# A change to a kernel

A Trainium2 kernel in raw Bass. Each change is traced through the code before it is run; then its result is given, and at the end why.

## The inputs

From the reference program:

~~~python
kernel_name = 'mk_vit_tower_cls_d1_tok_img512_r4_f48026'
~~~

The reference program's inputs, by name, type and shape:

~~~text
x: float32 [8, 512, 64, 2]
cls_tok: float32 [1, 1, 128]
L0_tok_w1: float32 [64, 8]
L0_tok_w2: float32 [64, 8]
L0_tok_w3: float32 [64, 64]
L0_tok_w4: float32 [64, 8]
L0_tok_w5: float32 [64, 8]
L0_tok_w6: float32 [64, 64]
L0_tok_w7: float32 [64, 8]
L0_tok_w8: float32 [64, 8]
L0_tok_w9: float32 [64, 64]
L0_tok_w10: float32 [64, 8]
L0_tok_w11: float32 [64, 8]
L0_tok_w12: float32 [64, 64]
L0_tok_alpha: float32 [1]
L0_tok_gamma: float32 [1]
L0_attn_Wq: float32 [128, 512]
L0_attn_Wk: float32 [128, 512]
L0_attn_rel_content_bias: float32 [1, 8, 1, 64]
L0_ffn_Wr: float32 [128, 8]
L0_ffn_br: float32 [8]
L0_ffn_W1: float32 [8, 128, 512]
L0_ffn_b1: float32 [8, 512]
L0_ffn_W2: float32 [8, 512, 128]
L0_ffn_b2: float32 [8, 128]
~~~

## The kernel

This version passes the check below. Parts that the changes do not touch are left out, as marked.

~~~python
from contextlib import ExitStack
import numpy as np
import concourse.bass as bass
from concourse import mybir
B, L, C = 8, 512, 64
D = 2 * C
DQ = C // 8
ATT = 4
H, DK = 8, 64
DV = D // H
EX, F = 8, 512
P = 128
LT = L // P
# ... lines 14 to 20 left out
AX_X = mybir.AxisListType.X
ROWS = 32
SHIFT = 3 * DQ
VW = C + 2
C_ID, C_SEL, C_HALF, C_IOTA = 0, P, 3 * P, 4 * P
C_MQ, C_MK, C_ONE, C_NHALF = C_IOTA + EX, C_IOTA + EX + 1, C_IOTA + EX + 2, C_IOTA + EX + 3
C_HOT = C_NHALF + 1
C_W = C_HOT + EX * B
# ... lines 29 to 46 left out
        c[e, C_HOT + e * B:C_HOT + (e + 1) * B] = 1.0
    return c
# ... lines 49 to 65 stand in the diff
        if s[0] in ELEMENT_KINDS:
            out.append(s)
            waiting.append(s)
            if len(waiting) > lag:
                out.append(("use", waiting.pop(0)))
            continue
        needs = {"norm": ("exp",), "mix": ("tanh",), "fin": ("relu",)}.get(s[0], ())
        while any(w[0] in needs for w in waiting):
# ... lines 74 to 90 stand in the diff
            return ctx.enter_context(nc.sbuf_tensor(name, shape, dt))
        def sem(name):
            return ctx.enter_context(nc.semaphore(name))
        con = sb("con", [P, C_W])
        wqk = sb("wqk", [P, 2 * P])
# ... lines 96 to 106 left out
        clsr = sb("clsr", [B, D])
        clsx = sb("clsx", [B, D])
# ... lines 109 to 114 left out
        cc = sb("cc", [P, 24])
        xin = sb("xin", [P, L])
        trnd = sb("trnd", [P, L], F32R)
        kz = sb("kz", [P, ATT, L], F32R)
        qs = sb("qs", [P, L], F32R)
        v1h, v1l = sb("v1h", [P, LT * ATT, VW], F32R), sb("v1l", [P, LT * ATT, VW], F32R)
        nm = sb("nm", [P, LT, P])
# ... lines 122 to 124 left out
        h1, h2 = sb("h1", [P, LT, D]), sb("h2", [P, LT, D])
        x = sb("x", [P, LT, D])
        xT = sb("xT", [P, L])
# ... lines 128 to 132 left out
        tk, tq = sb("tk", [P, L]), sb("tq", [P, L])
        sm = sb("sm", [P, 192])
        mx8 = sb("mx8", [P, LT, 8])
        ix8 = sb("ix8", [P, LT, 8], U32)
        rt = sb("rt", [P, 4, LT, EX])
        cwT = sb("cwT", [EX, L])
        mo = sb("mo", [P, 4, L])
# ... lines 140 to 145 left out
        W = ctx.enter_context(nc.psum_tensor("W", [P, 4, L], F32))
        AC = ctx.enter_context(nc.psum_tensor("AC", [P, 2, L], F32))
        M = ctx.enter_context(nc.psum_tensor("M", [P, L], F32))
        Y = ctx.enter_context(nc.psum_tensor("Y", [P, L], F32))
        ident = con[:, C_ID:C_ID + P]
# ... lines 151 to 153 left out
        hc = x[0:B, 2, :]
# ... lines 155 to 159 left out
        wts_in = [sem(f"wts_in{i}") for i in range(4)]
        wts_hi = sem("wts_hi")
        wts_lo = sem("wts_lo")
        pool_set = sem("pool_set")
        setup_pe, setup_dve, setup_act = sem("setup_pe"), sem("setup_dve"), sem("setup_act")
        xin_ready = sem("xin_ready")
        w_ready = sem("w_ready")
        w_read = [sem("w_read0"), sem("w_read1")]
        m_ready = sem("m_ready")
        m_read = sem("m_read")
# ... lines 170 to 175 stand in the diff
        var_ready = sem("var_ready")
        rstd_ready = sem("rstd_ready")
        x_ready = sem("x_ready")
# ... lines 179 to 183 left out
        logits_ready = sem("logits_ready")
        ex_ready = sem("ex_ready")
        cw_ready = sem("cw_ready")
# ... lines 187 to 195 left out
        tail_pe, tail_act, tail_pool, tail_done = sem("tail_pe"), sem("tail_act"), sem("tail_pool"), sem("tail_done")
        tail_dve, tail_z, tail_t, tail_x = sem("tail_dve"), sem("tail_z"), sem("tail_t"), sem("tail_x")
        tail_dve_l, tail_dve_w, tail_cols = sem("tail_dve_l"), sem("tail_dve_w"), sem("tail_cols")
        credit = [(prod_ready, 2), (acc_added, 2), (out_ready, 1), (fin_ready, 1), (out_done, 16)]
        def wait(eng, s, n, per, k):
            k += sum(c for t, c in credit if t is s)
            if isinstance(n, int):
                if n * per + k > 0:
# ... lines 204 to 212 stand in the diff
            at, k = {}, 0
            for s in steps:
                if takes.get(s[0], 0):
# ... lines 216 to 229 stand in the diff
                return self.e_at[step] % 2
            def wait_full(self, eng, step, j=0):
                wait(eng, w_ready, self.full, NW, self.w0 + self.w_at[step] + j + 1)
            def wait_read(self, eng, step, j=0, before=0):
                k = self.w0 + self.w_at[step] + j
# ... lines 235 to 249 stand in the diff
        nhalf = con[:, C_NHALF:C_NHALF + 1]
        m32 = e[:, 0, :].rearrange("p (h d) -> p h d", h=H)
# ... lines 252 to 254 left out
        def _(sp):
            sp.sem_inc(out_done, 16)
            for dst, src in SMALL:
                sp.dma_start(dst[:], A[src]).then_inc(consts_in, 16)
            sp.dma_start(xin[:], A["xT"][0]).then_inc(xin_ready, 16)
            for c in range(2 * EX):
                if c >= 4:
                    sp.wait_ge(wts_lo, c - 3)
                src = A["w1"][:, c, :] if c < EX else A["w2"][:, c - EX, :]
# ... lines 264 to 277 stand in the diff
                        wait(sp, cwd_done, m, 16, 16)
                        apart(sp)
                        wait(sp, prod_ready, m, EX, ex - 1)
                        sp.dma_start(cwb[:, ex % 2, :], cwd[ex:ex + 1, :].partition_broadcast(P)
                                     ).then_inc(cwb_ready[ex % 2], 16)
                    if s[0] == "fin":
                        wait(sp, out_ready, m, 1, 1)
                        if isinstance(m, int):
                            dst = A["out"][m, 1:L + 1, :].rearrange("(t p) d -> p t d", p=P)
# ... lines 287 to 293 stand in the diff
                                wait(sp, cwb_ready[k], m, 8 * EX, 8 * EX)
                        sp.dma_start(cwd, cwT[:]).then_inc(cwd_done, 16)
            rounds(sp, body)
            sp.wait_ge(tail_dve, 1)
            sp.dma_start(A["out"][:, 0, :], x[0:B, 3, :]).then_inc(tail_done, 16)
# ... lines 299 to 302 left out
        def _(pool):
# ... lines 304 to 313 left out
            def split_weights(c):
                pool.wait_ge(wts_hi, c + 1)
                hi, lo = (w1h, w1l) if c < EX else (w2h, w2l)
                g.tensor_tensor(lo[:, c % EX, :], mo[:, c % 4, :], hi[:, c % EX, :], ALU.subtract).then_inc(wts_lo, 1)
            def rstd(n, k):
                wait(pool, var_ready, n, 2, k + 1)
                g.tensor_tensor(sm[:, S_RS:S_RS + LT], sm[:, S_VE:S_VE + LT], nhalf.to_broadcast([P, LT]),
                                ALU.pow).then_inc(rstd_ready, 1)
            def values(n):
# ... lines 323 to 326 left out
                for lo in range(2):
                    for t in range(LT):
                        xv = x[:, t, :].rearrange("p (k q d) -> p k q d", k=2, q=4)
                        v = vz[:, t, :, :].rearrange("p (k q) c -> p k (q c)", k=2)
                        for q in range(4):
                            at = q * P + q * 2 * DV
# ... lines 333 to 338 left out
                        ins.then_inc(vz_ready, 1)
                    else:
# ... lines 341 to 353 stand in the diff
                    if s[0] == "use" and s[1][0] == "relu" and s[1][1] % 2 == 1:
                        ex = s[1][1] // 2
                        wait(pool, prod_ready, r.m, EX, ex + 1)
                        if ex == 0:
                            wait(pool, fin_ready, r.m, 1, 0)
                            apart(pool)
                            g.tensor_copy(acc[:], prod[:, 0, :]).then_inc(acc_added, 1)
                        else:
                            wait(pool, acc_added, r.m, EX, ex)
                            g.tensor_tensor(acc[:], acc[:], prod[:, ex % 2, :], ALU.add).then_inc(acc_added, 1)
# ... lines 364 to 367 left out
        def _(act):
# ... lines 369 to 371 left out
            def split_weights(c):
                act.wait_ge(wts_in[c % 4], 16 * (c // 4 + 1))
                a.copy((w1h if c < EX else w2h)[:, c % EX, :], mo[:, c % 4, :]).then_inc(wts_hi, 1)
            def elements(r, s):
# ... lines 376 to 388 left out
                else:
                    for k in range(2):
                        a.activation(dst[:, k, :], src[:, k, :], ACT.Relu, bias=b1T[:, 2 * i + k:2 * i + k + 1])
                    r.wait_e(act, parts_used, s, 2)
                    for k in range(2):
# ... lines 394 to 409 stand in the diff
                        r.wait_e(act, parts_used, s[1])
# ... lines 411 to 434 stand in the diff
                        h = s[1]
# ... lines 436 to 455 stand in the diff
            act.wait_ge(tail_dve_w, 1)
# ... lines 457 to 463 left out
        def _(dve):
# ... lines 465 to 467 left out
            links = [0]
            def link(ins, n=0, per=0):
# ... lines 470 to 477 stand in the diff
                apart(dve)
                for t in range(tiles):
                    ins = v.bn_aggr(mv[0:rows, 2 * t:2 * t + 2], bn[0:rows, 6 * t:6 * t + 6])
# ... lines 481 to 501 stand in the diff
                link(ins, n, per)
                apart(dve)
                for t in range(T):
# ... lines 505 to 520 stand in the diff
                                      float(DK) ** -0.5, None, ALU.mult)
            v.tensor_copy(u[:], Y[:, 0:H])
# ... lines 523 to 543 left out
            setup_links = links[0]
            def split(r, s):
# ... lines 546 to 548 left out
                if s[0] == "tanh":
                    v.tensor_copy(eh[:, es, :], e[:, es, :]).then_inc(hi_ready, 1)
# ... lines 551 to 561 stand in the diff
                        ex = s[1][1] // 2
# ... lines 563 to 565 left out
                        v.scalar_tensor_tensor(prod[:, ex % 2, :], Y[:], b2T[:, ex:ex + 1], cwb[:, ex % 2, :],
                                               ALU.add, ALU.mult).then_inc(prod_ready, 1)
                    elif s[0] == "fin":
                        wait(dve, fin_ready, m, 1, 1)
                        wait(dve, out_done, m, 16, 0)
                        v.tensor_tensor(outs[:].rearrange("p t d -> p (t d)"), Y[:],
# ... lines 572 to 589 stand in the diff
                        t, pair = divmod(s[1], 2)
# ... lines 591 to 595 left out
                    elif s[0] == "shift":
                        lastmax = ("max", N_MAX - 1)
# ... lines 598 to 606 stand in the diff
                        o = W[:, :, 0:ATT * (C + 1)].rearrange("p t (s k c) -> p t s k c", s=2, k=2)
                        den = sm[:, S_DEN:S_DEN + 16].rearrange("p (t s k) -> p t s k", s=2, k=2)
# ... lines 609 to 614 left out
                        ins = v.tensor_tensor(hv, o[:, :, :, 1, 0:C], den[:, :, :, 1:2].to_broadcast([P, LT, 2, C]),
                                              ALU.mult)
# ... lines 617 to 637 stand in the diff
                        links[0] += 1
                        wait(dve, chain, n, per, links[0])
                        dst = colc[:, n:n + 1] if isinstance(n, int) else colc[:, bass.ds(n, 1)]
                        v.tensor_scalar(dst, sm[:, S_ST:S_ST + 1], sm[:, S_SX:S_SX + 1], None, ALU.add)
                    elif s[0] == "g":
# ... lines 643 to 647 left out
                        v.tensor_tensor(gl[:, h % 2, :], gf[:], gh[:, h % 2, :], ALU.subtract).then_inc(g_ready, 1)
                    elif s[0] == "mix":
                        wait(dve, m_ready, n, NM, MU["mix"])
                        if m is not None:
                            wait(dve, out_ready, m, 1, 1)
# ... lines 653 to 691 stand in the diff
            link(v.tensor_copy(gf[:, 0:EX * FB * B], AC[:, 0, 0:EX * FB * B]))
            link(v.tensor_copy(gh[:, 0, 0:EX * FB * B], gf[:, 0:EX * FB * B]))
            v.tensor_tensor(gl[:, 0, 0:EX * FB * B], gf[:, 0:EX * FB * B], gh[:, 0, 0:EX * FB * B], ALU.subtract
                            ).then_inc(tail_x, 1)
# ... lines 696 to 698 left out
        def _(pe):
            mm, tr = nc.tensor.matmul, nc.tensor.transpose
# ... lines 701 to 728 left out
            def tile(t):
                return slice(t * P, (t + 1) * P)
            def use(r, s):
                kind, i = s
                es = r.eslot(s)
                r.wait_e(pe, parts_ready, s)
# ... lines 735 to 741 stand in the diff
                                    (eh[:, es, el_], el[:, es, el_]), half == 0 and k == 0, half == 1 and k == 1)
                elif kind == "tanh":
                    h, half = divmod(i, 2)
                    if h % 4 == 0 and half == 0:
                        wait(pe, ac_read[h // 4], r.n, 3, 2)
# ... lines 747 to 752 left out
                else:
# ... lines 754 to 757 left out
                    for k in range(2):
                        f, el_ = tile(2 * half + k), slice(k * L, (k + 1) * L)
                        ins = three(Y[:], (w2h[:, ex, f], w2l[:, ex, f]), (eh[:, es, el_], el[:, es, el_]),
# ... lines 761 to 767 stand in the diff
                        use(r, i)
                        continue
                    if kind in W_KINDS:
# ... lines 771 to 780 stand in the diff
                            ins = mm(W[:, 2 * r.slot(s, 1) + t // 2, c0:c0 + ATT * C], xin[:, tile(t)], wv[:],
                                     start=True, stop=True)
                        ins.then_inc(w_ready, 1)
                    elif kind == "max":
# ... lines 785 to 804 stand in the diff
                        ins.then_inc(w_ready, 1)
                    elif kind == "norm":
                        r.wait_read(pe, s, 1, before=1)
                        for k in range(2):
                            wait(pe, ac_read[k], n, 3, 2)
                        for t in range(LT):
                            for at in range(ATT):
                                ins = tr(W[:, t, at * (C + 1):(at + 1) * (C + 1)], ot[0:C + 1, at, tile(t)],
# ... lines 813 to 826 stand in the diff
                        if i == 0:
                            wait(pe, xp_ready, n, 1, 1)
                        wait(pe, m_read, n, NM, MU["g"] + i - 1)
                        three(M[:], (mh[:, i, :], ml[:, i, :]), (xh[:], xl[:]), True, True).then_inc(m_ready, 1)
# ... lines 831 to 838 left out
                    elif kind == "mix":
                        for k in range(2):
                            wait(pe, ac_read[k], n, 3, 3)
                        wait(pe, ck_ready, n, 1, 1)
                        wait(pe, m_read, n, NM, MU["mix"] - 1)
                        for t in range(LT):
                            mm(M[:, tile(t)], AT[:, 0, tile(t)], con[:, C_SEL:C_SEL + P], start=True, stop=False)
# ... lines 846 to 860 stand in the diff
                        ins.then_inc(m_ready, 1)
# ... lines 862 to 884 left out
            tr(M[0:B, 0:P], colc[:], ident).then_inc(tail_pe, 1)
            pe.wait_ge(tail_x, 1)
            tr(M[:, 0:B], clsx[:], ident[0:B, 0:B]).then_inc(tail_pe, 1)
            pe.wait_ge(tail_x, 2)
# ... lines 889 to 896 stand in the diff
                three(W[0:B, ex % 4, :], (xch, xcl), (w1h[:, ex, :], w1l[:, ex, :]), False, True).then_inc(tail_z, 1)
                if ex == 0:
                    pe.wait_ge(tail_dve_w, 1)
                    tr(M[0:EX, 0:B], rt[0:B, 0, 0, :], ident[0:B, 0:B]).then_inc(tail_pe, 1)
# ... lines 901 to 919 left out
    wqk, wv = np.zeros((D, 2 * P), f4), np.zeros((D, ATT * C), f4)
# ... lines 921 to 926 left out
    xT = i["x"].transpose(0, 3, 2, 1).reshape(B, D, L)
    Wq, Wk = i["L0_attn_Wq"], i["L0_attn_Wk"]
    W1, W2, b1, b2 = i["L0_ffn_W1"], i["L0_ffn_W2"], i["L0_ffn_b1"], i["L0_ffn_b2"]
# ... lines 930 to 951 left out
    A = {k: nc.dram_tensor(f"in_{k}", a.shape, F32, kind="ExternalInput").ap() for k, a in arrays.items()}
# ... lines 953 to 956 left out
~~~

## The check

Each version is built for the chip and then run in the instruction-level simulator with its race detector on. The run must end, and the outputs must be finite and agree with the reference within bounds. A version can fail by a data race, a semaphore race, a deadlock, NaN or inf, wrong values, a read of memory that it has not written, or a refusal by the build. The simulator fills memory that was never written with NaN and refuses most reads of bytes that still belong to an earlier tile.

## Change 1, to the kernel above

~~~diff
--- before.py
+++ after.py
@@ -49,17 +49,33 @@
 N_MAX, N_EXP, N_TANH, N_RELU = 2 * LT, 2 * ATT, 2 * H, 2 * EX
 ELEMENT_KINDS = ("exp", "tanh", "relu")
 LAG = 2
-ATTN_LINKS = 27
-def attention_steps():
-    s = [("proj", 0)] + [("max", i) for i in range(N_MAX)] + [("shift", 0)]
-    s += [("exp", i) for i in range(N_EXP)] + [("norm", 0), ("ln1", 0), ("gates", 0)]
-    s += [("g", 0)]
-    for h in range(H):
-        s += [("g", h + 1)] * (h + 1 < H) + [("tanh", 2 * h), ("tanh", 2 * h + 1)]
-    s += [("mix", 0), ("route", 0)]
-    return s
-def expert_steps():
-    return [("relu", i) for i in range(N_RELU)] + [("fin", 0)]
+CHAIN = 26
+def one(*kinds):
+    return [(k, 0) for k in kinds]
+def some(kind, a, b):
+    return [(kind, i) for i in range(a, b)]
+FIRST_HALF = one("proj") + some("max", 0, N_MAX) + one("shift") + some("exp", 0, N_EXP)
+ORDER = (
+    some("relu", 0, 2) + one("norm") + some("relu", 2, 3) + one("ln1") + some("relu", 3, 4) + one("xT")
+    + some("relu", 4, 5) + one("xp", "tk") + some("relu", 5, 6) + one("tq", "g")
+)
+for h_ in range(H):
+    ORDER += [("g", h_ + 1)] * (h_ + 1 < H) + some("tanh", 2 * h_, 2 * h_ + 1)
+    ORDER += some("relu", 6 + 2 * h_, 7 + 2 * h_) if h_ < 5 else []
+    ORDER += one("proj") if h_ == 5 else some("max", h_ - 6, h_ - 5) if h_ > 5 else []
+    ORDER += some("tanh", 2 * h_ + 1, 2 * h_ + 2)
+    ORDER += some("relu", 7 + 2 * h_, 8 + 2 * h_) if h_ < 5 else []
+    ORDER += one("fin") if h_ == 6 else []
+ORDER += (
+    some("max", 2, 3) + one("mix") + some("max", 3, 5) + one("ln2") + some("max", 5, 6) + one("yT")
+    + some("max", 6, 7) + one("yp") + some("max", 7, 8) + one("logits") + one("shift") + one("top2")
+    + some("exp", 0, 3) + one("cwT") + some("exp", 3, N_EXP)
+)
+FIRST_KINDS, EXPERT_KINDS = ("proj", "max", "shift", "exp"), ("relu", "fin")
+NO_EXPERTS = [s for s in ORDER if s[0] not in EXPERT_KINDS]
+NO_FIRST = [s for s in ORDER if s[0] not in FIRST_KINDS]
+EXPERTS = [s for s in ORDER if s[0] in EXPERT_KINDS]
+assert sorted(FIRST_HALF) == sorted(s for s in ORDER if s[0] in FIRST_KINDS) and len(EXPERTS) == N_RELU + 1
 def with_uses(steps, lag):
     out, waiting = [], []
     for s in steps:
@@ -74,17 +90,6 @@
             out.append(("use", waiting.pop(0)))
         out.append(s)
     return out + [("use", w) for w in waiting]
-def merge(a, e):
-    out, k = [], 0
-    for s in a:
-        if s[0] == "mix":
-            out += e[k:]
-            k = len(e)
-        out.append(s)
-        if s[0] in ("max", "tanh", "exp") and s[1] % 2 == 1 and k < len(e):
-            out += e[k:k + 1]
-            k += 1
-    return out
 def build(nc, A):
     with ExitStack() as ctx:
         def sb(name, shape, dt=F32):
@@ -170,6 +175,9 @@
         ac_read = [sem("ac_read0"), sem("ac_read1")]
         hi_ready = sem("hi_ready")
         parts_ready = sem("parts_ready")
+        q_made = sem("q_made")
+        q_ready = sem("q_ready")
+        v1_hi = sem("v1_hi")
         parts_used = sem("parts_used")
         rounded = sem("rounded")
         shift_ready = sem("shift_ready")
@@ -204,9 +212,6 @@
                     eng.wait_ge(s, n * per + k)
             else:
                 eng.wait_ge(s, n * per + k)
-        first = with_uses(attention_steps(), LAG)
-        both = with_uses(merge(attention_steps(), expert_steps()), LAG)
-        last = with_uses(expert_steps(), LAG)
         W_KINDS = {"proj": 2, "max": 1, "norm": 2, "exp": 1, "tanh": 1, "relu": 1}
         E_KINDS = {k: 1 for k in ELEMENT_KINDS}
         def positions(steps, takes):
@@ -216,14 +221,13 @@
                     at[s] = k
                     k += takes[s[0]]
             return at, k
-        (W1, NW1), (E1, NE1) = positions(first, W_KINDS), positions(first, E_KINDS)
-        (W2, NW), (E2, NE) = positions(both, W_KINDS), positions(both, E_KINDS)
-        (W3, _), (E3, _) = positions(last, W_KINDS), positions(last, E_KINDS)
-        assert NW1 % 2 == NW % 2 == NE1 % 2 == NE % 2 == 0
+        (_, NW), (_, NE) = positions(ORDER, W_KINDS), positions(ORDER, E_KINDS)
         class Round:
-            def __init__(self, steps, n, m, w_at, e_at, full, w0, e0):
-                self.steps, self.n, self.m = steps, n, m
-                self.w_at, self.e_at, self.full, self.w0, self.e0 = w_at, e_at, full, w0, e0
+            def __init__(self, steps, n, n1, m, full, w0, e0):
+                self.steps, self.n, self.n1, self.m = with_uses(steps, LAG), n, n1, m
+                (self.w_at, self.w_all), (self.e_at, self.e_all) = positions(steps, W_KINDS), positions(steps, E_KINDS)
+                self.full, self.w0, self.e0 = full, w0, e0
+                assert w0 % 2 == e0 % 2 == NW % 2 == NE % 2 == 0
             def slot(self, step, j=0):
                 return (self.w_at[step] + j) % 2
             def eslot(self, step):
@@ -235,15 +239,23 @@
                 wait(eng, w_read[k % 2], self.full, NW // 2, k // 2 + 1 - before)
             def wait_e(self, eng, s, step, before=0):
                 wait(eng, s, self.full, NE, self.e0 + self.e_at[step] + 1 - before)
+        r0 = Round(FIRST_HALF, None, 0, None, 0, 0, 0)
+        r1 = Round(NO_EXPERTS, 0, 1, None, 0, r0.w_all, r0.e_all)
+        W1, E1 = r0.w_all + r1.w_all, r0.e_all + r1.e_all
+        LOOP = B - 2
+        r8 = Round(NO_FIRST, B - 1, None, B - 2, LOOP, W1, E1)
+        r9 = Round(EXPERTS, None, None, B - 1, LOOP, W1 + r8.w_all, E1 + r8.e_all)
         def rounds(eng, body):
-            body(Round(first, 0, None, W1, E1, 0, 0, 0))
-            with eng.Fori(1, B) as b:
-                body(Round(both, b, b - 1, W2, E2, b - 1, NW1, NE1))
-            body(Round(last, None, B - 1, W3, E3, B - 1, NW1, NE1))
+            body(r0)
+            body(r1)
+            with eng.Fori(1, B - 1) as b:
+                body(Round(ORDER, b, b + 1, b - 1, b - 1, W1, E1))
+            body(r8)
+            body(r9)
         def apart(eng):
             eng.sem_inc(carried, 1)
-        MU = {"q": 1, "qs": 2, "xT": 3, "tk": 4, "tq": 5, "g": 6, "mix": 14, "yT": 15, "logits": 16, "cwT": 17}
-        NM = 17
+        MU = {"xT": 1, "tk": 2, "tq": 3, "g": 4, "mix": 12, "yT": 13, "logits": 14, "cwT": 15}
+        NM = 15
         XC, BK, TCC, CCX, T1, LOGIT = 0, 1, 2, 3, 4, 5
         VAR, RSTD, MV, BN = 8, 9, 10, 12
         S_BN, S_MV, S_VE, S_RS, S_DEN, S_MX, S_SX, S_ST, S_SB, S_R = 0, 24, 32, 36, 48, 64, 80, 81, 82, 96
@@ -264,14 +276,14 @@
                 sp.dma_start(mo[:, c % 4, :], src).then_inc(wts_in[c % 4], 16)
             sp.wait_ge(wts_lo, 2 * EX)
             def body(r):
-                n, m = r.n, r.m
+                n, n1, m = r.n, r.n1, r.m
                 for s in r.steps:
-                    if s[0] == "proj" and s[1] == 0 and n is not None:
+                    if s[0] == "proj":
                         r.wait_full(sp, s, 1)
-                        if isinstance(n, int):
-                            sp.dma_start(xin[:], A["xT"][n + 1]).then_inc(xin_ready, 16)
+                        if isinstance(n1, int):
+                            sp.dma_start(xin[:], A["xT"][n1 + 1]).then_inc(xin_ready, 16)
                         else:
-                            sp.dma_start(xin[:], A["xT"][bass.ds(n + 1, 1)].rearrange("a p n -> p (a n)")
+                            sp.dma_start(xin[:], A["xT"][bass.ds(n1 + 1, 1)].rearrange("a p n -> p (a n)")
                                          ).then_inc(xin_ready, 16)
                     if s[0] == "relu" and s[1] % 2 == 0:
                         ex = s[1] // 2
@@ -287,7 +299,7 @@
                         else:
                             dst = A["out"][bass.ds(m, 1), 1:L + 1, :].rearrange("a (t p) d -> p (a t) d", p=P)
                         sp.dma_start(dst, outs[:]).then_inc(out_done, 16)
-                    if s[0] == "route":
+                    if s[0] == "cwT":
                         wait(sp, m_read, n, NM, MU["cwT"])
                         if m is not None:
                             for k in range(2):
@@ -341,13 +353,12 @@
                         ins.then_inc(vz_hi, 1)
                         wait(pool, vz_hi, n, 1, 1)
             def body(r):
-                wsplit = 0
                 for s in r.steps:
-                    if r.m is None and s[0] in ("max", "tanh") and wsplit < 2 * EX:
-                        split_weights(wsplit)
-                        wsplit += 1
+                    if r is r1 and s[0] == "tanh":
+                        split_weights(s[1])
+                    if s[0] == "norm":
+                        rstd(r.n, 1)
                     if s[0] == "ln1":
-                        rstd(r.n, 1)
                         values(r.n)
                     if s[0] == "mix":
                         rstd(r.n, 2)
@@ -394,16 +405,17 @@
                         ins = a.activation(dh[:, k, :], src[:, k, :], ACT.Relu, bias=b1T[:, 2 * i + k:2 * i + k + 1])
                     ins.then_inc(w_read[slot], 1)
             def body(r):
-                n = r.n
-                wsplit = 0
+                n, n1 = r.n, r.n1
                 for s in r.steps:
+                    if r is r1 and s[0] == "tanh":
+                        split_weights(s[1])
                     if s[0] in ELEMENT_KINDS:
                         elements(r, s)
                     elif s[0] == "use" and s[1][0] == "exp" and s[1][1] % 2 == 1:
                         at = s[1][1] // 2
                         r.wait_e(act, parts_used, s[1])
-                        if at == 0 and not isinstance(n, int):
-                            wait(act, m_ready, n, NM, MU["mix"] - NM)
+                        if at == 0 and n is not None:
+                            wait(act, m_ready, n, NM, MU["mix"])
                         a.copy(ot[0:C + 1, at, :], AC[0:C + 1, at % 2, :]).then_inc(ac_read[at % 2], 1)
                     elif s[0] == "use" and s[1][0] == "tanh" and s[1][1] in (H - 1, 2 * H - 1):
                         k = s[1][1] // H
@@ -411,24 +423,22 @@
                         a.copy(AT[:, k, :], AC[:, k, :]).then_inc(ac_read[k], 1)
                     elif s[0] == "proj":
                         r.wait_full(act, s)
-                        if not isinstance(n, int):
-                            wait(act, m_read, n, NM, MU["qs"] - NM)
+                        wait(act, q_ready, n1, 2, 0)
                         a.activation(trnd[:], W[:, 2 * r.slot(s), :], ACT.Identity,
                                      bias=con[:, C_ONE:C_ONE + 1]).then_inc(rounded, 1)
-                        wait(act, m_ready, n, NM, MU["q"])
+                        wait(act, q_made, n1, 2, 1)
                         r.wait_read(act, s)
-                        a.copy(trnd[:], M[:]).then_inc(rounded, 1)
+                        a.copy(trnd[:], AC[:, 0, :]).then_inc(rounded, 1)
                     elif s[0] == "shift":
-                        wait(act, m_ready, n, NM, MU["qs"])
-                        a.copy(trnd[:], M[:]).then_inc(rounded, 1)
-                    elif s[0] == "ln1":
+                        wait(act, q_made, n1, 2, 2)
+                        a.copy(trnd[:], AC[:, 0, :]).then_inc(rounded, 1)
+                    elif s[0] == "xT":
                         wait(act, m_ready, n, NM, MU["xT"])
                         a.activation(xT[:], M[:], ACT.Identity, accum_out=sm[:, S_SX:S_SX + 1]).then_inc(m_read, 1)
-                    elif s[0] == "gates":
+                    elif s[0] == "tk":
                         wait(act, m_ready, n, NM, MU["tk"])
-                        if not isinstance(n, int):
-                            pass
                         a.activation(tk[:], M[:], ACT.Tanh, scale=0.5, bias=cc[:, BK:BK + 1]).then_inc(m_read, 1)
+                    elif s[0] == "tq":
                         wait(act, m_ready, n, NM, MU["tq"])
                         a.activation(tq[:], M[:], ACT.Tanh, scale=0.5).then_inc(m_read, 1)
                     elif s[0] == "g":
@@ -436,20 +446,16 @@
                         wait(act, m_ready, n, NM, MU["g"] + h)
                         wait(act, g_ready, n, H, h)
                         a.activation(gf[:], M[:], ACT.Identity, bias=u[:, h:h + 1]).then_inc(m_read, 1)
-                    elif s[0] == "mix":
+                    elif s[0] == "yT":
                         wait(act, m_ready, n, NM, MU["yT"])
                         a.copy(xT[:], M[:]).then_inc(m_read, 1)
-                    elif s[0] == "route":
+                    elif s[0] == "logits":
                         wait(act, logits_ready, n, 1, 1)
                         a.activation(rt[:, 1, :, :], rt[:, 0, :, :], ACT.Exp).then_inc(ex_ready, 1)
+                    elif s[0] == "cwT":
                         wait(act, m_ready, n, NM, MU["cwT"])
                         wait(act, cwd_done, n, 16, 0)
                         a.copy(cwT[:], M[0:EX, :]).then_inc(m_read, 1)
-                    if r.m is None and s[0] in ("max", "tanh") and wsplit < 2 * EX:
-                        split_weights(wsplit)
-                        wsplit += 1
-                if r.m is None:
-                    assert wsplit == 2 * EX
             rounds(act, body)
             act.wait_ge(tail_dve_l, 1)
             a.activation(rt[0:B, 1, 0, :], rt[0:B, 0, 0, :], ACT.Exp).then_inc(tail_act, 1)
@@ -470,8 +476,7 @@
                 links[0] += 1
                 ins.then_inc(chain, 1)
                 wait(dve, chain, n, per, links[0])
-            def layer_norm(src, dst, tiles, n, per, k_rstd, rows=P, bn=None, mv=None, ve=None, rs=None,
-                           rstd=rstd_ready, n_rstd=None, per_rstd=0):
+            def moments(src, tiles, rows, bn, mv, ve, n, per):
                 for t in range(tiles):
                     ins = v.bn_stats(bn[0:rows, 6 * t:6 * t + 6], src(t))
                 link(ins, n, per)
@@ -481,21 +486,22 @@
                 link(ins, n, per)
                 v.tensor_scalar(ve[0:rows, 0:tiles], mv[0:rows, 1:2 * tiles:2], LN_EPS, None, ALU.add
                                 ).then_inc(var_ready, 1)
-                wait(dve, rstd, n_rstd, per_rstd, k_rstd)
+            def normalise(src, dst, tiles, rows, mv, rs):
                 for t in range(tiles):
                     ins = v.tensor_scalar(dst(t), src(t), mv[0:rows, 2 * t:2 * t + 1], rs[0:rows, t:t + 1],
                                           ALU.subtract, ALU.mult)
                 return ins
-            def top2(rows, T, n, per, exp_sem, n_e, per_e, k_e, lg_sem):
-                r0, r1, r2, r3 = (rt[0:rows, i, 0:T, :] for i in range(4))
-                mxs, den = sm[0:rows, S_MX:S_MX + T], sm[0:rows, S_R:S_R + T]
-                link(v.tensor_reduce(mxs, r0, AX_X, ALU.max), n, per)
-                v.tensor_tensor(r0, r0, mxs.unsqueeze(2).to_broadcast([rows, T, EX]), ALU.subtract
-                                ).then_inc(lg_sem, 1)
-                wait(dve, exp_sem, n_e, per_e, k_e)
-                link(v.tensor_reduce(den, r1, AX_X, ALU.add), n, per)
+            def less_maximum(rows, T, n, per, signal):
+                r0_, mxs = rt[0:rows, 0, 0:T, :], sm[0:rows, S_MX:S_MX + T]
+                link(v.tensor_reduce(mxs, r0_, AX_X, ALU.max), n, per)
+                v.tensor_tensor(r0_, r0_, mxs.unsqueeze(2).to_broadcast([rows, T, EX]), ALU.subtract
+                                ).then_inc(signal, 1)
+            def top2(rows, T, n, per):
+                r0_, r1_, r2_, r3_ = (rt[0:rows, i, 0:T, :] for i in range(4))
+                den = sm[0:rows, S_R:S_R + T]
+                link(v.tensor_reduce(den, r1_, AX_X, ALU.add), n, per)
                 link(v.reciprocal(den, den), n, per)
-                link(v.tensor_tensor(r1, r1, den.unsqueeze(2).to_broadcast([rows, T, EX]), ALU.mult), n, per)
+                link(v.tensor_tensor(r1_, r1_, den.unsqueeze(2).to_broadcast([rows, T, EX]), ALU.mult), n, per)
                 apart(dve)
                 for t in range(T):
                     ins = v.max(mx8[0:rows, t, :], rt[0:rows, 1, t, :])
@@ -505,16 +511,16 @@
                     ins = v.max_index(ix8[0:rows, t, :], mx8[0:rows, t, :], rt[0:rows, 1, t, :])
                 link(ins, n, per)
                 iota = con[0:rows, C_IOTA:C_IOTA + EX].unsqueeze(1).to_broadcast([rows, T, EX])
-                v.tensor_tensor(r2, iota, ix8[0:rows, 0:T, 0:1].to_broadcast([rows, T, EX]), ALU.is_equal)
-                link(v.tensor_tensor(r3, iota, ix8[0:rows, 0:T, 1:2].to_broadcast([rows, T, EX]), ALU.is_equal),
+                v.tensor_tensor(r2_, iota, ix8[0:rows, 0:T, 0:1].to_broadcast([rows, T, EX]), ALU.is_equal)
+                link(v.tensor_tensor(r3_, iota, ix8[0:rows, 0:T, 1:2].to_broadcast([rows, T, EX]), ALU.is_equal),
                      n, per)
-                link(v.tensor_tensor(r2, r2, r3, ALU.add), n, per)
-                return v.tensor_tensor(r0, r2, r1, ALU.mult)
+                link(v.tensor_tensor(r2_, r2_, r3_, ALU.add), n, per)
+                return v.tensor_tensor(r0_, r2_, r1_, ALU.mult)
             dve.wait_ge(consts_in, 16 * len(SMALL))
-            ins = layer_norm(lambda t: clsr[:], lambda t: clsx[:], 1, 0, 0, 1, rows=B, bn=cc[:, BN:BN + 6],
-                             mv=cc[:, MV:MV + 2], ve=cc[:, VAR:VAR + 1], rs=cc[:, RSTD:RSTD + 1],
-                             n_rstd=0, per_rstd=0)
-            ins.then_inc(setup_dve, 1)
+            moments(lambda t: clsr[:], 1, B, cc[:, BN:BN + 6], cc[:, MV:MV + 2], cc[:, VAR:VAR + 1], 0, 0)
+            dve.wait_ge(rstd_ready, 1)
+            normalise(lambda t: clsr[:], lambda t: clsx[:], 1, B, cc[:, MV:MV + 2], cc[:, RSTD:RSTD + 1]
+                      ).then_inc(setup_dve, 1)
             dve.wait_ge(setup_pe, 2)
             for k in range(2):
                 ins = v.tensor_scalar(m32[:, 4 * k:4 * k + 4, :], AC[:, k, :].rearrange("p (h d) -> p h d", h=4),
@@ -551,11 +557,10 @@
                     wait(dve, hi_ready, r.n, N_TANH, s[1] + 1)
                 v.tensor_tensor(el[:, es, :], e[:, es, :], eh[:, es, :], ALU.subtract).then_inc(parts_ready, 1)
             def body(r):
-                n, m = r.n, r.m
-                if n is not None:
-                    links[0] = setup_links
+                n, n1, m = r.n, r.n1, r.m
+                links[0] = setup_links
                 for s in r.steps:
-                    per = ATTN_LINKS
+                    per = CHAIN
                     if s[0] in ELEMENT_KINDS:
                         split(r, s)
                     elif s[0] == "use" and s[1][0] == "relu" and s[1][1] % 2 == 1:
@@ -572,18 +577,19 @@
                                         h2[:].rearrange("p t d -> p (t d)"), ALU.add).then_inc(out_ready, 1)
                     elif s[0] == "proj":
                         b0, b1 = 2 * r.slot(s), 2 * r.slot(s, 1)
-                        wait(dve, rounded, n, 3, 1)
+                        wait(dve, rounded, n1, 3, 1)
                         for a in range(ATT):
                             q = slice(a * ROWS, (a + 1) * ROWS)
                             ins = v.scalar_tensor_tensor(kz[q, a, :], trnd[q, :], con[q, C_MK:C_MK + 1], W[q, b0, :],
                                                          ALU.mult, ALU.add)
                         ins.then_inc(w_read[r.slot(s)], 1)
-                        wait(dve, rounded, n, 3, 2)
-                        v.scalar_tensor_tensor(qs[:], trnd[:], con[:, C_MQ:C_MQ + 1], M[:], ALU.mult, ALU.add
-                                               ).then_inc(m_read, 1)
+                        wait(dve, rounded, n1, 3, 2)
+                        v.scalar_tensor_tensor(qs[:], trnd[:], con[:, C_MQ:C_MQ + 1], AC[:, 0, :], ALU.mult, ALU.add
+                                               ).then_inc(q_ready, 1)
                         r.wait_full(dve, s, 1)
                         vv = W[:, b1:b1 + 2, :].rearrange("p k (g c) -> p (k g) c", c=C)
-                        link(v.tensor_copy(v1h[:, :, 0:C], vv), n, per)
+                        v.tensor_copy(v1h[:, :, 0:C], vv).then_inc(v1_hi, 1)
+                        wait(dve, v1_hi, n1, 1, 1)
                         v.tensor_tensor(v1l[:, :, 0:C], vv, v1h[:, :, 0:C], ALU.subtract
                                         ).then_inc(w_read[r.slot(s, 1)], 1)
                     elif s[0] == "max":
@@ -598,9 +604,9 @@
                         r.wait_read(dve, lastmax)
                         r.wait_read(dve, ("max", N_MAX - 2))
                         v.tensor_copy(nm[:, :, SHIFT + 1::ROWS], nm[:, :, SHIFT::ROWS]).then_inc(shift_ready, 1)
-                        wait(dve, rounded, n, 3, 3)
-                        v.scalar_tensor_tensor(qs[:], trnd[:], con[:, C_MQ:C_MQ + 1], M[:], ALU.mult, ALU.add
-                                               ).then_inc(m_read, 1)
+                        wait(dve, rounded, n1, 3, 3)
+                        v.scalar_tensor_tensor(qs[:], trnd[:], con[:, C_MQ:C_MQ + 1], AC[:, 0, :], ALU.mult, ALU.add
+                                               ).then_inc(q_ready, 1)
                     elif s[0] == "norm":
                         assert r.slot(s) == 0
                         r.wait_full(dve, s, 1)
@@ -617,21 +623,23 @@
                         ins.then_inc(w_read[0], 1)
                         r.wait_read(dve, s)
                         v.tensor_tensor(h1[:], h1[:], x[:], ALU.add).then_inc(w_read[1], 1)
+                        r.wait_read(dve, s, 1)
+                        moments(lambda t: h1[:, t, :], LT, P, sm[:, S_BN:], sm[:, S_MV:], sm[:, S_VE:], n, per)
                     elif s[0] == "ln1":
-                        r.wait_read(dve, ("norm", 0), 1)
-                        ins = layer_norm(lambda t: h1[:, t, :], lambda t: x[:, t, :], LT, n, per, 2,
-                                         bn=sm[:, S_BN:], mv=sm[:, S_MV:], ve=sm[:, S_VE:], rs=sm[:, S_RS:],
-                                         n_rstd=n, per_rstd=2)
-                        ins.then_inc(x_ready, 1)
+                        wait(dve, rstd_ready, n, 2, 2)
+                        normalise(lambda t: h1[:, t, :], lambda t: x[:, t, :], LT, P, sm[:, S_MV:], sm[:, S_RS:]
+                                  ).then_inc(x_ready, 1)
+                    elif s[0] == "xp":
                         wait(dve, m_read, n, NM, MU["xT"])
                         link(v.tensor_copy(xh[:], xT[:]), n, per)
                         v.tensor_tensor(xl[:], xT[:], xh[:], ALU.subtract).then_inc(xp_ready, 1)
                         link(v.tensor_tensor(sm[:, S_SB:S_SB + 1], sm[:, S_SX:S_SX + 1], cc[:, XC:XC + 1], ALU.add),
                              n, per)
-                    elif s[0] == "gates":
+                    elif s[0] == "tk":
                         wait(dve, m_read, n, NM, MU["tk"])
                         v.tensor_scalar(tk[:], tk[:], cc[:, XC:XC + 1], sm[:, S_SB:S_SB + 1], ALU.mult, ALU.add
                                         ).then_inc(ck_ready, 1)
+                    elif s[0] == "tq":
                         wait(dve, m_read, n, NM, MU["tq"])
                         v.tensor_tensor_reduce(out=tq[:], in0=tq[:], in1=xT[:], scale=1.0, scalar=0.0, op0=ALU.mult,
                                                op1=ALU.add, accum_out=sm[:, S_ST:S_ST + 1]).then_inc(chain, 1)
@@ -653,39 +661,46 @@
                         v.tensor_tensor(h2[:].rearrange("p t d -> p (t d)"), M[:],
                                         h1[:].rearrange("p t d -> p (t d)"), ALU.add).then_inc(m_read, 1)
                         wait(dve, m_read, n, NM, MU["mix"])
+                        moments(lambda t: h2[:, t, :], LT, P, sm[:, S_BN:], sm[:, S_MV:], sm[:, S_VE:], n, per)
+                    elif s[0] == "ln2":
+                        wait(dve, rstd_ready, n, 2, 3)
                         wait(dve, vz_ready, n, 1, 1)
-                        ins = layer_norm(lambda t: h2[:, t, :], lambda t: x[:, t, :], LT, n, per, 3,
-                                         bn=sm[:, S_BN:], mv=sm[:, S_MV:], ve=sm[:, S_VE:], rs=sm[:, S_RS:],
-                                         n_rstd=n, per_rstd=2)
-                        ins.then_inc(x_ready, 1)
+                        normalise(lambda t: h2[:, t, :], lambda t: x[:, t, :], LT, P, sm[:, S_MV:], sm[:, S_RS:]
+                                  ).then_inc(x_ready, 1)
+                    elif s[0] == "yp":
                         wait(dve, m_read, n, NM, MU["yT"])
                         link(v.tensor_copy(yh[:], xT[:]), n, per)
                         v.tensor_tensor(yl[:], xT[:], yh[:], ALU.subtract).then_inc(yp_ready, 1)
-                    elif s[0] == "route":
+                    elif s[0] == "logits":
                         wait(dve, m_ready, n, NM, MU["logits"])
                         v.tensor_tensor(rt[:, 0, :, :], M[:, 0:LT * EX].rearrange("p (t e) -> p t e", e=EX),
                                         brb[:].unsqueeze(1).to_broadcast([P, LT, EX]), ALU.add).then_inc(m_read, 1)
                         wait(dve, m_read, n, NM, MU["logits"])
-                        top2(P, LT, n, per, ex_ready, n, 1, 1, logits_ready).then_inc(cw_ready, 1)
+                        less_maximum(P, LT, n, per, logits_ready)
+                    elif s[0] == "top2":
+                        wait(dve, ex_ready, n, 1, 1)
+                        top2(P, LT, n, per).then_inc(cw_ready, 1)
                 if n is not None:
-                    assert links[0] - setup_links == ATTN_LINKS, links[0] - setup_links
+                    assert links[0] - setup_links == CHAIN, links[0] - setup_links
             rounds(dve, body)
-            links[0] = setup_links + B * ATTN_LINKS
+            links[0] = setup_links + B * CHAIN
             link(v.tensor_scalar(colc[:], colc[:], cc[:, CCX:CCX + 1], 0.5, ALU.add, ALU.mult))
             v.tensor_copy(sm[:, 0:1], con[:, 0:1]).then_inc(tail_cols, 1)
             dve.wait_ge(tail_pe, 1)
             link(v.tensor_tensor(hc, clsr[:], M[0:B, 0:P], ALU.add))
-            ins = layer_norm(lambda t: hc, lambda t: clsx[:], 1, 0, 0, 1, rows=B, bn=cc[:, BN:BN + 6],
-                             mv=cc[:, MV:MV + 2], ve=cc[:, VAR:VAR + 1], rs=cc[:, RSTD:RSTD + 1],
-                             rstd=tail_pool, n_rstd=0)
-            ins.then_inc(tail_x, 1)
+            moments(lambda t: hc, 1, B, cc[:, BN:BN + 6], cc[:, MV:MV + 2], cc[:, VAR:VAR + 1], 0, 0)
+            dve.wait_ge(tail_pool, 1)
+            normalise(lambda t: hc, lambda t: clsx[:], 1, B, cc[:, MV:MV + 2], cc[:, RSTD:RSTD + 1]
+                      ).then_inc(tail_x, 1)
             dve.wait_ge(tail_pe, 2)
             link(v.tensor_copy(xcT, M[:, 0:B]))
             link(v.tensor_copy(xch, xcT))
             v.tensor_tensor(xcl, xcT, xch, ALU.subtract).then_inc(tail_x, 1)
             dve.wait_ge(tail_pe, 3)
             link(v.tensor_tensor(rt[0:B, 0, 0, :], M[0:B, 0:EX], brb[0:B, :], ALU.add))
-            top2(B, 1, 0, 0, tail_act, 0, 0, 1, tail_dve_l).then_inc(tail_dve_w, 1)
+            less_maximum(B, 1, 0, 0, tail_dve_l)
+            dve.wait_ge(tail_act, 1)
+            top2(B, 1, 0, 0).then_inc(tail_dve_w, 1)
             dve.wait_ge(tail_pe, 4)
             v.tensor_copy(cwT[:, 0:B], M[0:EX, 0:B]).then_inc(tail_x, 1)
             dve.wait_ge(tail_pe, 5)
@@ -735,7 +750,7 @@
                 if kind == "exp":
                     at, half = divmod(i, 2)
                     if half == 0:
-                        wait(pe, ac_read[at % 2], r.n, 3, at // 2)
+                        wait(pe, ac_read[at % 2], r.n1, 3, at // 2)
                     for k in range(2):
                         g, el_ = (2 * half + k) * ATT + at, slice(k * L, (k + 1) * L)
                         ins = three(AC[0:C + 1, at % 2, :], (v1h[:, g, 0:C + 1], v1l[:, g, 0:C + 1]),
@@ -761,7 +776,7 @@
                                     half == 0 and k == 0, half == 1 and k == 1)
                 ins.then_inc(parts_used, 1)
             def body(r):
-                n, m = r.n, r.m
+                n, n1, m = r.n, r.n1, r.m
                 for s in r.steps:
                     kind, i = s
                     if kind == "use":
@@ -771,10 +786,10 @@
                         r.wait_read(pe, s, before=1)
                         slot = r.slot(s)
                     if kind == "proj":
-                        wait(pe, xin_ready, n, 16, 16)
+                        wait(pe, xin_ready, n1, 16, 16)
                         mm(W[:, 2 * slot, :], wqk[:, P:2 * P], xin[:], start=True, stop=True).then_inc(w_ready, 1)
-                        wait(pe, m_read, n, NM, 0)
-                        mm(M[:], wqk[:, 0:P], xin[:], start=True, stop=True).then_inc(m_ready, 1)
+                        wait(pe, ac_read[0], n1, 3, 0)
+                        mm(AC[:, 0, :], wqk[:, 0:P], xin[:], start=True, stop=True).then_inc(q_made, 1)
                         r.wait_read(pe, s, 1, before=1)
                         for t in range(LT):
                             c0 = (t % 2) * ATT * C
@@ -785,20 +800,20 @@
                         t, pair = divmod(i, 2)
                         if i == 0:
                             r.wait_read(pe, ("proj", 0))
-                            wait(pe, m_read, n, NM, MU["q"])
+                            wait(pe, q_ready, n1, 2, 1)
                         for k in range(2):
                             ins = mm(W[:, 2 * slot + k, :], qs[:, tile(t)], kz[:, 2 * pair + k, :], start=True, stop=True)
                         ins.then_inc(w_ready, 1)
                     elif kind == "shift":
-                        wait(pe, shift_ready, n, 1, 1)
+                        wait(pe, shift_ready, n1, 1, 1)
                         for t in range(LT):
-                            ins = mm(M[:, tile(t)], nm[:, t, :], ident, start=False, stop=t == LT - 1,
+                            ins = mm(AC[:, 0, tile(t)], nm[:, t, :], ident, start=False, stop=t == LT - 1,
                                      skip_group_check=True)
-                        ins.then_inc(m_ready, 1)
+                        ins.then_inc(q_made, 1)
                     elif kind == "exp":
                         at, half = divmod(i, 2)
                         if i == 0:
-                            wait(pe, m_read, n, NM, MU["qs"])
+                            wait(pe, q_ready, n1, 2, 2)
                             r.wait_read(pe, ("proj", 0), 1)
                         for k in range(2):
                             ins = mm(W[:, 2 * slot + k, :], kz[:, at, tile(2 * half + k)], qs[:], start=True, stop=True)
@@ -813,14 +828,16 @@
                                          ident[0:C + 1, 0:C + 1])
                             if t % 2:
                                 ins.then_inc(w_ready, 1)
-                    elif kind == "ln1":
+                    elif kind == "xT":
+                        wait(pe, m_read, n, NM, 0)
                         wait(pe, x_ready, n, 2, 1)
                         for t in range(LT):
                             ins = tr(M[:, tile(t)], x[:, t, :], ident)
                         ins.then_inc(m_ready, 1)
-                    elif kind == "gates":
+                    elif kind == "tk":
                         wait(pe, m_read, n, NM, MU["xT"])
                         mm(M[:], rrep[:], xT[:], start=True, stop=True).then_inc(m_ready, 1)
+                    elif kind == "tq":
                         wait(pe, m_read, n, NM, MU["tk"])
                         mm(M[:], grep[:], xT[:], start=True, stop=True).then_inc(m_ready, 1)
                     elif kind == "g":
@@ -846,15 +863,17 @@
                             mm(M[:, tile(t)], AT[:, 1, tile(t)], con[:, C_SEL + P:C_SEL + 2 * P], start=False, stop=False)
                             ins = mm(M[:, tile(t)], tk[:, tile(t)], con[:, C_HALF:C_HALF + P], start=False, stop=True)
                         ins.then_inc(m_ready, 1)
+                    elif kind == "yT":
                         wait(pe, x_ready, n, 2, 2)
                         for t in range(LT):
                             ins = tr(M[:, tile(t)], x[:, t, :], ident)
                         ins.then_inc(m_ready, 1)
-                    elif kind == "route":
+                    elif kind == "logits":
                         wait(pe, m_read, n, NM, MU["yT"])
                         for t in range(LT):
                             ins = mm(M[:, t * EX:(t + 1) * EX], xT[:, tile(t)], wr[:], start=True, stop=True)
                         ins.then_inc(m_ready, 1)
+                    elif kind == "cwT":
                         wait(pe, cw_ready, n, 1, 1)
                         for t in range(LT):
                             ins = tr(M[0:EX, tile(t)], rt[:, 0, t, :], ident)
@@ -889,8 +908,8 @@
             mm(M[0:B, 0:EX], xcT, wr[:], start=True, stop=True).then_inc(tail_pe, 1)
             for ex in range(EX):
                 if ex == 0:
-                    Round(last, None, B - 1, W3, E3, B - 1, NW1, NE1).wait_read(pe, ("relu", N_RELU - 1))
-                    Round(last, None, B - 1, W3, E3, B - 1, NW1, NE1).wait_read(pe, ("relu", N_RELU - 2))
+                    r9.wait_read(pe, ("relu", N_RELU - 1))
+                    r9.wait_read(pe, ("relu", N_RELU - 2))
                 if ex >= 4:
                     pe.wait_ge(tail_act, ex - 2)
                 mm(W[0:B, ex % 4, :], con[0:EX, C_HOT + ex * B:C_HOT + (ex + 1) * B], b1e[:], start=True, stop=False)
~~~

### Trace

1. The diff, in order.
- Step lists: `merge` and two list builders give way to `FIRST_HALF`, `ORDER`, `NO_EXPERTS`, `NO_FIRST`, `EXPERTS`. `ATTN_LINKS` 27 becomes `CHAIN` 26.
- New semaphores `q_made`, `q_ready`, `v1_hi`.
- `Round` gains `n1` and builds its own positions. `rounds` runs r0, r1, a loop b=1..6, r8, r9.
- `MU`/`NM`: 17 becomes 15.
- SP: `proj` prefetches `xin` by `n1`; `route` becomes `cwT`.
- Pool: `split_weights` moves to the tanh steps of r1; `rstd(n, 1)` moves to `norm`.
- ACT: the same split move; q is copied from `AC[:, 0, :]`; steps are renamed.
- DVE: `layer_norm` and `top2` are divided; q comes from AC bank 0; the `v1h` link becomes `v1_hi`.
- PE: q and shift go to `AC[:, 0, :]`; steps are divided; the tail uses r9.

2. Counts. r0 takes proj 2 + max 8 + exp 8 = 18 of W and 8 of E. r1 takes 2+8+2+8+16 = 36 of W and 24 of E, so W1 = 54 and E1 = 32. A loop trip takes 52 and 40. r8 takes 34 and 32. All bases are even, so the asserts hold. `norm` stands at W position 2 in `ORDER` and `NO_FIRST` and at 0 in `NO_EXPERTS`: slot 0 each time. `full` is b-1 in the loop and 6 in r8 and r9, which matches six trips.

3. `CHAIN`. Proj's one `link` became `v1_hi`, so 27 - 1 = 26. r0 has n = None; a `link` there would fail, and the printed parts of `proj`, `max` and `shift` contain none. The left-out lines of `max` cannot be checked.

4. Does M keep its order with 15 uses? Reads per image: xT, tk, tq, eight g, mix, yT, logits, cwT = 15. g 0 waits for `MU["g"] + i - 1` = 3, the count after tq. Mix waits for 11. yT waits for `x_ready`, which DVE gives after its own mix read of M. Consistent.

5. Is AC bank 0 free when proj for image n1 writes it? `wait(pe, ac_read[0], n1, 3, 0)` needs 3·n1: two exp copies and one tanh copy for each earlier image. For n1 = 1 that is 3. The tanh copy comes at use tanh 7, which lag 2 places right after tanh 9, before h_ = 5's proj. Tanh 8 to 15 accumulate in AC bank 1. So the shift matmuls with `start=False` find bits set by proj's `start=True`; the PSUM page of the Trainium skill says such a write adds where the bit is set. The first exp use of bank 0 follows `wait(pe, q_ready, n1, 2, 2)`, after both q reads. This closes in the steady state. At r0 the count is 0, so the setup reads of AC must be ordered by setup lines; part of these are left out.

6. `trnd`, `qs`, `v1h`. ACT overwrites `trnd` after `wait(act, q_ready, n1, 2, 0)`, and later after `r.wait_read(act, s)`. DVE writes `v1h` after `r.wait_full(dve, s, 1)`, which follows on PE all exp uses of the image before. PE reads `v1l` after `r.wait_read(pe, ("proj", 0), 1)`. Ordered.

7. `xin` supply. Before the rounds, SP issues one load: `sp.dma_start(xin[:], A["xT"][0]).then_inc(xin_ready, 16)`, value 16. PE proj waits with `wait(pe, xin_ready, n1, 16, 16)`: 16 in r0 and 32 in r1 (n1 = 1). The second 16 comes from SP's proj step of r0, `sp.dma_start(xin[:], A["xT"][n1 + 1])` with n1 = 0. When does SP reach that step?

8. SP's program before its body is the weight loop, with `sp.wait_ge(wts_lo, c - 3)` for c >= 4, and then `sp.wait_ge(wts_lo, 2 * EX)`, that is 16. Only then does `rounds` start on SP. So the second `xin` load requires sixteen Pool `split_weights` calls, each of which does `pool.wait_ge(wts_hi, c + 1)` and so needs the matching call on ACT.

9. Where do the ACT calls stand now? `if r is r1 and s[0] == "tanh": split_weights(s[1])`. None is in r0. In r1, call c comes at tanh c. For h_ = 5 the order is: g 6, tanh 10, proj, tanh 11. So calls 0 to 10 precede proj and calls 11 to 15 follow it.

10. Following r1 by hand. ACT does calls 0 to 10, `wts_hi` = 11; Pool follows to `wts_lo` = 11. SP's loop passes through c = 14 (which needs 11) and issues that load; c = 15 needs 12, so SP stops there. PE finishes what precedes proj and then waits for `xin_ready` >= 32, holding 16. ACT at proj runs `r.wait_full(act, s)`, which needs PE's W matmul of proj, so ACT stops before tanh 11. Pool at call 11 waits for `wts_hi` >= 12. SP waits for `wts_lo` >= 12.

11. Could something break the ring? The `credit` list has no entry for `xin_ready`, `wts_lo` or `wts_hi`, so no head start exists. The only other split place, the `r.m is None` count over max and tanh steps, is deleted. `split_weights` has no printed caller besides the tanh steps. PE takes its steps in list order and proj's first matmul follows the `xin_ready` wait. The ring is PE (xin) → SP (weights) → Pool → ACT (call 11) → PE (proj). In the old order all sixteen calls fell in the first round, whose only proj used the initial `xin`, so SP's block was harmless.

12. Remaining places. `rstd` values: `var_ready` at norm is 2n+2 and `rstd_ready` for ln1 2n+2, for ln2 2n+3; consistent. SP's cwT step waits for `cwb_ready` before overwriting `cwd`. The highest `xin` index is 8, from n1 = 7, as under the old loop's b = 7. The tail's r9 waits name relu 14 and 15, present in `EXPERTS`.

13. Weighing. The ring of steps 8 to 11 arises on every schedule, in r1 before any output is stored. The unseen setup reads of AC are only a possible concern. The forecast is that four engines, and DVE behind them, wait for ever in the second round.

Verdict before the run: it deadlocks (chance of passing: 3 in 100).

### Result

The version deadlocked.

~~~text
DeadlockException: Deadlock detected!
simulate(): machine quiescent with 42 timeline(s) still parked — deadlock:
  core 0 I-1836: parked on SemWait { wait: SyncWait { sync_type: semaphore, id: 125, ant_name: Some("rounded"), wait_mode: sem_ge_imm, wait_value: Some(4), wait_reg: None }, receive_overhead_ns: 7 }
  core 0 I-3483: parked on SemWait { wait: SyncWait { sync_type: semaphore, id: 111, ant_name: Some("xin_ready"), wait_mode: sem_ge_imm, wait_value: Some(32), wait_reg: None }, receive_overhead_ns: 29 }
[cut]
~~~

## Trying a fix

Steps 7 to 11 found this ring. `xin_ready` with wait value 32 is PE's `proj` wait in r1 (16 + 16); `rounded` with 4 is DVE's there, 3·1 + 1. The message is cut after two of 42 parked timelines. All sixteen ACT calls must precede that `proj`; two per tanh step finish at tanh 7.

~~~diff
--- before.py
+++ after.py
@@ -408,6 +408,7 @@
                 n, n1 = r.n, r.n1
                 for s in r.steps:
-                    if r is r1 and s[0] == "tanh":
-                        split_weights(s[1])
+                    if r is r1 and s[0] == "tanh" and s[1] < EX:
+                        split_weights(2 * s[1])
+                        split_weights(2 * s[1] + 1)
                     if s[0] in ELEMENT_KINDS:
                         elements(r, s)
~~~

ACT makes calls 0 to 15 at tanh 0 to 7, all before r1's `proj`. Pool's sixteen calls have no `proj` wait between them, so `wts_lo` reaches 16 and SP loads `xin`. Call order and counts stay. ACT call 4 now waits at tanh 2 for Pool's call 0, which follows `values`; its left-out waits are likely met earlier. The main risk is a race or wait in the merged loop that the deadlock hid, since no version has yet run it. Chance of passing: 75 in 100.

The patched version passed the check.

The pass confirms that the ring is gone and that the merged loop holds no fault the check sees; the patched version was not run on a chip. The patch cures the fault, and gives up one ACT split per tanh step. "All sixteen ACT calls must precede that `proj`" holds only while SP keeps `sp.wait_ge(wts_lo, 2 * EX)` before its rounds. Dropping that wait alone would not break the ring: SP's weight loop still waits for `wts_lo` >= 12 at c = 15, ahead of its rounds, so ACT calls 0 to 11 would still have to precede that `proj`. The forecast's word on the waits of `values` guesses at left-out lines.

## Why change 1 failed

An engine runs its program in order, so work that SP issues only inside its rounds cannot go out before the waits that stand ahead of them are met. Before the change, all sixteen splits fell in the first round, whose one `proj` used the `xin` load issued ahead of the weight loop.

A chip would hang too (not run): the Trainium skill's hang page lists unsatisfiable semaphore waits as a cause.

The trace in hindsight. The forecast of the deadlock was right, and steps 7 to 11 decided it.

Step 5 is too broad on use tanh 7, "which lag 2 places right after tanh 9". That holds in r1. In the loop, relu 13 also counts as a waiting element, so the use comes right after tanh 8, still before proj.

Step 3 rested partly on left-out `max` lines and step 5 on left-out setup reads of AC. The patched version alters neither, and it passed, so those doubts are settled for the simulator.

To carry over. When work is moved to later steps of a round, check each engine whose program blocks before its rounds on that work's semaphore, and whether the moved steps stand behind something that this engine issues only inside its rounds.
